# Skill mixture of experts, layer norm, then routed ternary-weight feed-forward layer

A Trainium2 kernel in raw Bass, and a series of changes to it. Each change is traced through the code, then its result is given.

TensorE first computes the conditioning experts for eight batches. It then works through a list of feed-forward units: shared units over all tokens, tile units over tokens sorted by expert, and dense units that run every expert on the last batch. For each unit TensorE runs `first_layer` into `ps_z`, ScalarE runs `silu` into `s_sb`, TensorE runs `second_layer` into `ps_y`, and VectorE adds the result to `x_tok` or copies it to `y_sb`. GpSimd scatters the normalised tokens to DRAM and gathers the routed results, and SP loads most of the inputs and stores the output batches. The engines are ordered by counting semaphores such as `silu_done`, `y_done`, `y_taken` and `out_ready`, and PSUM banks are reused between phases under counts of the same kind.

## The inputs

The reference program's inputs, by name, type and shape:

~~~text
x: float32 [8, 256, 128]
cond_8: float32 [8, 8]
L0_cond_skill_gate: float32 [8, 128, 512]
L0_cond_skill_up: float32 [8, 128, 512]
L0_cond_skill_down: float32 [8, 512, 128]
L0_cond_shared_gate: float32 [128, 512]
L0_cond_shared_up: float32 [128, 512]
L0_cond_shared_down: float32 [512, 128]
L0_ffn_shared_w1: float32 [256, 128]
L0_ffn_shared_w2: float32 [128, 256]
L0_ffn_expert_w1: float32 [8, 256, 128]
L0_ffn_expert_w2: float32 [8, 128, 256]
L0_ffn_router_w: float32 [8, 128]
L0_ffn_ln_gamma: float32 [128]
L0_ffn_ln_beta: float32 [128]
~~~

## The kernel

This version passes the check below. Parts that the changes do not touch are left out, as marked.

~~~python
from contextlib import ExitStack
import concourse.bass as bass
from concourse import mybir
P = 128
ALU = mybir.AluOpType
ACT = mybir.ActivationFunctionType
F32 = mybir.dt.float32
F16 = mybir.dt.float16
U32 = mybir.dt.uint32
AX = mybir.AxisListType.X
WS = 256.0
LN_EPS = 1e-5
MIN_SCALE = 1e-5
def span(start, size):
    return slice(start, start + size) if isinstance(start, int) else bass.ds(start, size)
def moe_adaln_ffn(nc, x, cond, g_w, u_w, d_w, sg_w, su_w, sd_w, fs1, fs2, fe1, fe2, router, gamma, beta, out):
    B, S, D = x.shape
    E, _, I = g_w.shape
    NE, F, _ = fe1.shape
    assert (B, S, D, E, I, NE, F) == (8, 256, P, 8, 512, 8, 256)
    T = B * S
    BT = 2 * S
    NB = T // BT
    NT = BT // P
    NJ = S // P
    W = 3 * I
    SH = E
    NF = NE + 1
    FC = F // P
    K2 = 2
    F2_DVE = 6
    DOWN_LAG = 3
    SHQ = 2 * B
    NQ = SHQ + 4 * B
    PARTS = [(0, NT), (NT, NT), (2 * NT, NT), (3 * NT, NJ), (3 * NT + NJ, NJ)]
    TT = NB * NT
    NG = 2
    G0 = [0, 2 * NT]
    GN = [2 * NT, NT + NJ]
    GP = [2, 4]
    GT = [n + NE - 1 for n in GN]
    DN = TT - NJ
    TILE_UNITS = [(0, 0, 4), (0, 4, 4), (0, 8, 4), (0, 12, 3), (1, 0, 4), (1, 4, 3), (1, 7, 3), (1, 10, 3)]
    assert all(sum(n for g, _, n in TILE_UNITS if g == h) == GT[h] for h in range(NG))
    UNITS = ([("shared", n) for n in range(NB)] + [("dense", 0)]
             + [("tiles", j) for j in range(len(TILE_UNITS))] + [("dense", d) for d in range(1, NE // 2)])
    LAST_SHARED = UNITS.index(("shared", NB - 1))
    SPLITS = [u for u, (kind, _) in enumerate(UNITS) if kind != "dense"]
    RING = [u for u in SPLITS if u != LAST_SHARED]
    sorted_dram = [nc.dram_tensor(f"sorted_scratch{g}", (GT[g] * P, D), F32, kind="Internal").ap() for g in range(NG)]
    routed_dram = [nc.dram_tensor(f"routed_scratch{g}", (GT[g] * P, D), F32, kind="Internal").ap() for g in range(NG)]
    with ExitStack() as ctx:
        def sb(name, shape, dt=F32):
            return ctx.enter_context(nc.sbuf_tensor(name, shape, dt))
        def sem(name):
            return ctx.enter_context(nc.semaphore(name))
# ... lines 57 to 77 left out
        SH_SLOT = 4
        SLOTS = [3] + [e // 2 + 1 if e % 2 else e // 2 - 1 for e in range(1, E)]
# ... lines 80 to 147 left out
        def bank(name):
            return ctx.enter_context(nc.psum_tensor(name, [P, 512], F32))
        ps_gate = [bank("ps_gate0"), bank("ps_gate1")]
        ps_up = [bank("ps_up0"), bank("ps_up1")]
        ps_out = [bank("ps_out0"), bank("ps_out1")]
        ps_a = bank("ps_a")
        ps_b = bank("ps_b")
        x_bank = [ps_a, ps_b, ps_a, ps_b]
        ps_z = [ps_gate[0], ps_up[0]]
        ps_y = [ps_gate[1], ps_up[1]]
        ps_hT = ps_out
        t1_bank = [ps_a, ps_a, ps_a, ps_a, ps_out[0]]
        t2_bank = [ps_b, ps_b, ps_b, ps_b, ps_a]
        x_in = [sem(f"x_in{n}") for n in range(NB)]
        shared_in = [sem(f"shared_in{n}") for n in range(3)]
        expert_in = [sem("expert_in_even"), sem("expert_in_odd")]
        cond_in = sem("cond_in")
        small_in = sem("small_in")
        ffn_in = sem("ffn_in")
# ... lines 167 to 240 left out
        def w_cols(e, part, col):
            return span(e * (2 * W) + (part * W + col), P)
        def raw_cols(slot, part):
            return region[:, span(slot * W + part * I, I)]
        def raw_down(slot):
            return raw_cols(slot, 2).rearrange("p (c d) -> p c d", d=D)
        def w_hi(e, col, size):
            return span(e * (2 * W) + col, size)
        def w_lo(e, col, size):
            return span(e * (2 * W) + (W + col), size)
        def spread(ap, n):
            return ap.unsqueeze(2).broadcast_to([P, ap.shape[1], n])
        def over_rows(ap, n):
            return ap.unsqueeze(1).broadcast_to([P, n, ap.shape[1]])
        def alo_of(Q):
            return (alo_pool, Q + 1) if Q < SHQ else (alo_dve, Q - SHQ + 1)
        def part_cols(part):
            first, tiles = PARTS[part]
            return [(first + t, slice((first + t) % NT * P, ((first + t) % NT + 1) * P)) for t in range(tiles)]
        def unit_rows(j):
            _, first, tiles = TILE_UNITS[j]
            return slice(first * P, (first + tiles) * P)
        def group_units(g):
            return [j for j, (h, _, _) in enumerate(TILE_UNITS) if h == g]
        def hx_of(u):
            return hx_last if u == LAST_SHARED or UNITS[u][0] == "dense" else hx16[RING.index(u) % 2]
        def split_no(u):
            return SPLITS.index(u if UNITS[u][0] != "dense" else LAST_SHARED)
        @block.sync
        def _(sp):
            def load_x(n):
                sp.dma_start(x_tok[:, n * BT:(n + 1) * BT].rearrange("p (b r) -> p b r", b=2),
                             x[2 * n:2 * n + 2].rearrange("b (p j) d -> p b (j d)", j=NJ)).then_inc(x_in[n], 16)
            def load_expert(e):
                slot, done = SLOTS[e], expert_in[e % 2]
                if e >= 2:
                    sp.wait_ge(done, 48 * (e // 2))
                users = [at for at in range(e) if SLOTS[at] == slot]
                if slot == SH_SLOT or users:
                    sp.wait_ge(wlo_done, max(users[-1] + 2, 3) if users else 1)
                sp.dma_start(raw_cols(slot, 0), g_w[e]).then_inc(done, 16)
                sp.dma_start(raw_cols(slot, 1), u_w[e]).then_inc(done, 16)
                sp.dma_start(raw_down(slot), d_w[e].rearrange("(c p) d -> p c d", p=P)).then_inc(done, 16)
            load_x(0)
            sp.dma_start(raw_cols(SH_SLOT, 1), su_w).then_inc(shared_in[1], 16)
            load_expert(0)
            load_x(1)
            sp.dma_start(raw_down(SH_SLOT), sd_w.rearrange("(c p) d -> p c d", p=P)).then_inc(shared_in[2], 16)
            load_x(2)
            load_x(3)
            load_expert(1)
            sp.dma_start(router_sb[:, :], router).then_inc(small_in, 16)
            sp.dma_start(gamma_sb[:, :], gamma.rearrange("(p a) -> p a", a=1)).then_inc(small_in, 16)
            sp.dma_start(beta_sb[:, :], beta.rearrange("(p a) -> p a", a=1)).then_inc(small_in, 16)
            for e in range(2, E):
                load_expert(e)
                if e == 3:
                    sp.dma_start(f1_raw[:, 0:F].rearrange("p (c d) -> p c d", d=D),
                                 fs1.rearrange("(c p) d -> p c d", p=P)).then_inc(ffn_in, 16)
                    sp.dma_start(f2_raw[:, 0:F], fs2).then_inc(ffn_in, 16)
                if e == 4:
                    sp.dma_start(f1_raw[:, F:].rearrange("p (c d) -> p c d", d=D),
                                 fe1.rearrange("e (c p) d -> p (e c) d", p=P)).then_inc(ffn_in, 16)
                if e == 6:
                    sp.dma_start(f2_raw[:, F:].rearrange("p (e f) -> p e f", f=F),
                                 fe2.rearrange("e d f -> d e f")).then_inc(ffn_in, 16)
            sp.wait_ge(const_done, 1)
            for g in range(NG):
                sp.dma_start(sorted_dram[g].rearrange("(i p) d -> p i d", p=P),
                             over_rows(zeros[:, :], GT[g])).then_inc(cleared, 16)
            sp.wait_ge(wlo_done, E + 1)
            for f in range(NF):
                sp.wait_ge(tern_done, f + 1)
                for c in range(FC):
                    cols = slice(f * F + c * P, f * F + (c + 1) * P)
                    sp.dma_start(tern1T[:, cols], tern1[:, cols], transpose=True).then_inc(tern_in[f > 0], 16)
            for j, (g, _, n) in enumerate(TILE_UNITS):
                sp.wait_ge(scattered[g], 16 * GN[g])
                if j >= 4:
                    sp.wait_ge(ht_done, j - 3)
                sp.dma_start(hs_sb[j % 4][:, 0:n, :],
                             sorted_dram[g][unit_rows(j)].rearrange("(i p) d -> p i d", p=P)).then_inc(hs_in[j % 4], 16)
            def store(first, n, count):
                sp.wait_ge(out_ready, count)
                sp.dma_start(out[first:first + n].rearrange("b (p j) d -> p b (j d)", j=NJ),
                             x_tok[:, first * S:(first + n) * S].rearrange("p (b r) -> p b r", b=n)
                             ).then_inc(out_stored, 16)
            store(0, 2, 1)
            store(2, 2, 2)
            store(B - 1, 1, 3)
            store(4, 2, 4)
            store(B - 2, 1, 5)
            sp.wait_ge(out_stored, 16 * 5)
        @block.tensor
        def _(pe):
            def gate_up(Q, e):
                half, batch = Q % 2, Q // 2 if Q < SHQ else (Q - SHQ) // 4
                xs = slice(batch * S, (batch + 1) * S)
                for bank_, base, used, done in ((ps_gate[half], 0, gelu_done, gate_done),
# ... lines 340 to 351 left out
            def down(Q, e):
                if Q < SHQ:
                    batch, first, final = Q // 2, Q % 2 == 0, Q % 2 == 1
                    if first and batch >= 2:
                        pe.wait_ge(out_taken, batch - 1)
                    if Q == 0:
                        pe.wait_ge(wlo_done, 1)
                else:
                    batch, first, final = (Q - SHQ) // 4, Q % 4 == 0, Q % 4 == 3
                    if first:
                        pe.wait_ge(out_taken, B + batch - 1)
                alo, count = alo_of(Q)
                pe.wait_ge(alo, count)
                dst = ps_out[batch % 2][:, 0:S]
                for m in range(2):
                    col = 2 * I + (2 * (Q % 2) + m) * P
                    hi, lo = (a16[:, Q % 4, part, m * S:(m + 1) * S] for part in range(2))
                    pe.matmul(dst, w16[:, w_cols(e, 0, col)], hi, start=first and m == 0, stop=False)
                    pe.matmul(dst, w16[:, w_cols(e, 0, col)], lo, start=False, stop=False)
                    last = pe.matmul(dst, w16[:, w_cols(e, 1, col)], hi, start=False, stop=final and m == 1)
                last.then_inc(down_done, 1)
            def x_transpose(n):
# ... lines 374 to 376 left out
                for t in range(NT):
                    last = pe.transpose(x_bank[n][:, t * P:(t + 1) * P],
                                        x_tok[:, (n * NT + t) * P:(n * NT + t + 1) * P], ident[:, :])
                last.then_inc(xt_done, 1)
            def to_tokens(part):
                first, tiles = PARTS[part]
                pe.wait_ge(out_taken, B + (first + tiles) // NJ)
                if part >= 1:
                    pe.wait_ge(norm_done, min(part, 3))
                for _, cols in part_cols(part):
                    last = pe.transpose(t1_bank[part][:, cols], c_sb[:, cols], ident[:, :])
                last.then_inc(t1_done, 1)
            def to_features(part, bank_free, count):
                pe.wait_ge(norm_done, part + 1)
                pe.wait_ge(bank_free, count)
                for t, cols in part_cols(part):
                    last = pe.transpose(t2_bank[part][:, cols], norm[:, t, :], ident[:, :])
                last.then_inc(t2_done, 1)
            def logits(part):
                at = PARTS[part][0] % NT * P
                pe.wait_ge(h_done, part + 1)
                for i, (t, _) in enumerate(part_cols(part)):
                    last = pe.matmul(t2_bank[part][:, at + i * NE:at + (i + 1) * NE], h_all[:, t * P:(t + 1) * P],
                                     routerT[:, :], start=True, stop=True)
                last.then_inc(logits_done, 1)
            def second_weights(k, bank_, bank_free, count):
                pe.wait_ge(bank_free, count)
                for f in range(2 * k, min(2 * k + 2, NF)):
                    if f < F2_DVE:
                        pe.wait_ge(wq_dve, f + 1)
                    else:
                        pe.wait_ge(wq_pool, f - F2_DVE + 1)
                    for c in range(FC):
                        last = pe.transpose(bank_[:, (f % 2) * F + c * P:(f % 2) * F + (c + 1) * P],
                                            f2_raw[:, f * F + c * P:f * F + (c + 1) * P], ident[:, :])
                last.then_inc(w2t_done, 1)
            def ranks(g):
                pe.wait_ge(chosen_done, GP[g])
                wide = (GN[g] + 1) * NE
                picks = chosen_e[g][:, :, :].rearrange("p t e -> p (t e)")
                pe.matmul(ps_b[:, 0:wide], earlier[:, :], picks, start=True, stop=False)
                for s in range(1, GN[g] + 1):
                    last = pe.matmul(ps_b[:, s * NE:wide], ones[:, :], picks[:, 0:wide - s * NE], start=False,
                                     stop=s == GN[g])
                last.then_inc(rank_done, 1)
            def chosen(m):
                at = (m // 2) * 8 + m % 2
                return pe.value_load(top_i[0:1, at:at + 1], min_val=0, max_val=E - 1)
            pe.wait_ge(const_done, 1)
# ... lines 426 to 435 left out
            pe.wait_ge(small_in, 48)
            pe.transpose(ps_b[:, 0:NE], router_sb[:, :], ident[0:NE, 0:NE]).then_inc(rt_ready, 1)
            pe.wait_ge(pick, 2 * B)
            pe.wait_ge(wlo_done, E + 1)
            experts += [chosen(0)] * 2
            for Q in range(SHQ, NQ):
# ... lines 442 to 449 left out
                if (i, q) == (1, 2):
                    second_weights(0, ps_b, rt_copied, 1)
                if (i, q) == (2, 3):
                    second_weights(1, ps_b, ldif_done, 1)
                if i >= 1 and q == 4:
                    to_tokens(i - 1)
                if (i, q) == (2, 5):
                    second_weights(2, ps_b, w2_done, 2)
                if (i, q) == (3, 4):
                    ranks(0)
                if (i, q) == (3, 7):
                    second_weights(3, ps_b, slots_ready, 1)
                down(Q - DOWN_LAG, experts[Q - DOWN_LAG])
            def sorted_T(j):
                n = TILE_UNITS[j][2]
                pe.wait_ge(hs_in[j % 4], 16 * (j // 4 + 1))
                if j >= 2:
                    pe.wait_ge(ht_taken, j - 1)
                elif j == 1:
                    pe.wait_ge(w2_done, 5)
                else:
                    pe.wait_ge(norm_done, len(PARTS))
                for t in range(n):
                    last = pe.transpose(ps_hT[j % 2][:, t * P:(t + 1) * P], hs_sb[j % 4][:, t, :], ident[:, :])
                last.then_inc(ht_done, 1)
            tile_experts = {}
            def experts_of(j):
                g, first, n = TILE_UNITS[j]
                pe.wait_ge(tiles_ready, g + 1)
                _, tile_experts[j] = nc.values_load_multi_w_load_instructions(
                    tile_e[g][0:1, first:first + n], engines=[mybir.EngineType.PE], min_val=1, max_val=NE,
                    bass_reorder=False)
            def first_layer(u):
                kind, at = UNITS[u]
                hx = hx_of(u)
                pe.wait_ge(hx_done, split_no(u) + 1)
                if kind == "shared":
                    pe.wait_ge(tern_in[0], 16 * FC)
                else:
                    pe.wait_ge(tern_in[1], 16 * FC * NE)
                for k in range(2):
                    if u == 0:
                        pe.wait_ge((gelu_done, prod_done)[k], NQ - 1)
                    else:
                        pe.wait_ge(silu_done, 2 * u + k - 1)
                    if kind == "shared":
                        for part in range(2):
                            last = pe.matmul(ps_z[k][:, :], tern1T[:, k * P:(k + 1) * P], hx[:, part, :],
                                             start=part == 0, stop=part == 1)
                    elif kind == "dense":
                        f = 2 * at + k + 1
                        for c in range(FC):
                            for part in range(2):
                                last = pe.matmul(ps_z[k][:, c * S:(c + 1) * S],
                                                 tern1T[:, f * F + c * P:f * F + (c + 1) * P], hx[:, part, S:2 * S],
                                                 start=part == 0, stop=part == 1)
                    else:
                        for t in range(2 * k, min(2 * k + 2, TILE_UNITS[at][2])):
                            for c in range(FC):
                                w = tern1T[:, bass.ds(tile_experts[at][t] * F + c * P, P)]
                                col = (t % 2) * F + c * P
                                for part in range(2):
                                    last = pe.matmul(ps_z[k][:, col:col + P], w, hx[:, part, t * P:(t + 1) * P],
                                                     start=part == 0, stop=part == 1)
                    last.then_inc(z_done, 1)
            def second_layer(u):
                kind, at = UNITS[u]
                pe.wait_ge(w2_done, 1 if kind == "shared" else 5)
                if u < 2:
                    pe.wait_ge((gelu_done, prod_done)[u], NQ)
                else:
                    pe.wait_ge(y_taken, u - 1)
                pe.wait_ge(silu_done, 2 * u + 2)
                for t in range(TILE_UNITS[at][2] if kind == "tiles" else NT):
                    for c in range(FC):
                        if kind == "shared":
                            s = s_sb[(2 * u + c) % 4][:, t * P:(t + 1) * P]
                            w = w2q[:, c * P:(c + 1) * P]
                        elif kind == "dense":
                            s = s_sb[(2 * u + t // NJ) % 4][:, c * S + t % NJ * P:c * S + (t % NJ + 1) * P]
                            f = 2 * at + t // NJ + 1
                            w = w2q[:, f * F + c * P:f * F + (c + 1) * P]
                        else:
                            col = (t % 2) * F + c * P
                            s = s_sb[(2 * u + t // 2) % 4][:, col:col + P]
                            w = w2q[:, bass.ds(tile_experts[at][t] * F + c * P, P)]
                        last = pe.matmul(ps_y[u % 2][:, t * P:(t + 1) * P], s, w, start=c == 0, stop=c == FC - 1)
                last.then_inc(y_done, 1)
# ... lines 538 to 541 left out
            down(NQ - 2, experts[NQ - 2])
            first_layer(1)
            logits(2)
            down(NQ - 1, experts[NQ - 1])
            second_layer(0)
            to_features(3, ldif_done, 3)
            to_tokens(4)
            second_weights(4, ps_hT[1], out_taken, 2 * B)
            first_layer(2)
            logits(3)
            second_layer(1)
            to_features(4, norm_done, 4)
            ranks(1)
            second_layer(2)
            logits(4)
            experts_of(0)
            first_layer(3)
            first_layer(4)
            second_layer(3)
            sorted_T(0)
            second_layer(4)
            sorted_T(1)
            T0 = UNITS.index(("tiles", 0))
            for j in range(len(TILE_UNITS)):
                first_layer(T0 + j)
                if j + 1 < len(TILE_UNITS):
                    experts_of(j + 1)
                if j + 2 < len(TILE_UNITS):
                    sorted_T(j + 2)
                if j >= 1:
                    second_layer(T0 + j - 1)
            for u in range(T0 + len(TILE_UNITS), len(UNITS)):
                first_layer(u)
                second_layer(u - 1)
            second_layer(len(UNITS) - 1)
        @block.scalar
        def _(act):
            act.dma_start(raw_cols(SH_SLOT, 0), sg_w).then_inc(shared_in[0], 16)
# ... lines 580 to 583 left out
            def shared_hi(part):
                act.wait_ge(shared_in[part], 16)
                act.activation(w16[:, w_hi(SH, part * I, I)], raw_cols(SH_SLOT, part), ACT.Copy,
                               scale=WS).then_inc(whi_done, 1)
            def x_hi(n):
                act.wait_ge(xt_done, n + 1)
                act.activation(x16[:, 0, n * BT:(n + 1) * BT], x_bank[n][:, :], ACT.Copy).then_inc(xhi_done, 1)
            def expert_hi(e, slot, part, done, loads):
                act.wait_ge(expert_in[done], loads)
                act.activation(w16[:, w_hi(e, part * I, I)], raw_cols(slot, part), ACT.Copy,
                               scale=WS).then_inc(whi_done, 1)
# ... lines 595 to 600 left out
            def act_part_hi(Q):
                act.wait_ge(prod_done, Q + 1)
                if Q >= 4:
                    act.wait_ge(down_done, Q - 3)
                act.activation(a16[:, Q % 4, 0, :], a_sb[:, Q % 2, :], ACT.Copy).then_inc(ahi_done, 1)
# ... lines 606 to 629 left out
            def abs_sums(f):
# ... lines 631 to 635 left out
                act.activation(abs_junk[:, F:2 * F], f2_raw[:, f * F:(f + 1) * F], ACT.Abs, scale=1.0 / F,
                               accum_out=sums[:, 3 * f + FC:3 * f + FC + 1]).then_inc(abs_done, 1)
            def second_weights(k, bank_):
                cols = slice(2 * k * F, min(2 * k + 2, NF) * F)
                act.wait_ge(w2t_done, k + 1)
                act.activation(w2q[:, cols], bank_[:, 0:cols.stop - cols.start], ACT.Copy).then_inc(w2_done, 1)
            def normalise(part):
                act.wait_ge(rstd_done, part + 1)
                for t, cols in part_cols(part):
                    last = act.activation(norm[:, t, :], t1_bank[part][:, cols], ACT.Identity,
                                          bias=shift[:, t % NT:t % NT + 1], scale=rstd[:, t % NT:t % NT + 1])
                last.then_inc(norm_done, 1)
            def features(part):
                first, tiles = PARTS[part]
                act.wait_ge(t2_done, part + 1)
                act.activation(h_all[:, first * P:(first + tiles) * P],
                               t2_bank[part][:, first % NT * P:(first % NT + tiles) * P], ACT.Identity, bias=beta_sb[:, :],
                               scale=gamma_sb[:, :]).then_inc(h_done, 1)
            act.wait_ge(small_in, 48)
            act.wait_ge(ffn_in, 64)
            act.wait_ge(rt_ready, 1)
            act.activation(routerT[:, :], ps_b[:, 0:NE], ACT.Copy).then_inc(rt_copied, 1)
            abs_sums(0)
            for Q in range(SHQ, NQ):
# ... lines 660 to 680 left out
            def sorted_features(j):
                n = TILE_UNITS[j][2] * P
                act.wait_ge(ht_done, j + 1)
                if j >= 2:
                    act.wait_ge(hx_done, split_no(UNITS.index(("tiles", j - 2))) + 1)
                act.activation(hsT[j % 2][:, 0:n], ps_hT[j % 2][:, 0:n], ACT.Identity, bias=beta_sb[:, :],
                               scale=gamma_sb[:, :]).then_inc(ht_taken, 1)
            def silu(u):
                kind, at = UNITS[u]
                if u >= 2:
                    act.wait_ge(y_done, u - 1)
                if kind == "tiles":
                    g, first, n = TILE_UNITS[at]
                    act.wait_ge(tile_scales, g + 1)
                for k in range(2):
                    dst = s_sb[(2 * u + k) % 4]
                    act.wait_ge(z_done, 2 * u + k + 1)
                    if kind == "shared":
                        last = act.activation(dst[:, :], ps_z[k][:, :], ACT.Silu, scale=scales[:, k:k + 1])
                    elif kind == "dense":
                        for c in range(FC):
                            f = 2 * at + k + 1
                            last = act.activation(dst[:, c * S:(c + 1) * S], ps_z[k][:, c * S:(c + 1) * S], ACT.Silu,
                                                  scale=scales[:, 3 * f + c:3 * f + c + 1])
                    else:
                        for t in range(2 * k, min(2 * k + 2, n)):
                            for c in range(FC):
                                col = (t % 2) * F + c * P
                                last = act.activation(dst[:, col:col + P], ps_z[k][:, col:col + P], ACT.Silu,
                                                      scale=tile_scale[g][:, c, first + t:first + t + 1])
                    last.then_inc(silu_done, 1)
            def store_routed(j):
                g, _, n = TILE_UNITS[j]
                act.wait_ge(y_taken, UNITS.index(("tiles", j)) + 1)
                act.dma_start(routed_dram[g][unit_rows(j)].rearrange("(i p) d -> p i d", p=P),
                              y_sb[j % 2][:, 0:n, :]).then_inc(y_stored[j % 2], 16)
            act_part_hi(NQ - 1)
            act.wait_ge(thr_done, NF)
            silu(0)
            features(2)
            normalise(3)
            silu(1)
            features(3)
            second_weights(4, ps_hT[1])
            normalise(4)
            silu(2)
            features(4)
            silu(3)
            silu(4)
            act.wait_ge(ldif_done, len(PARTS))
            act.activation(lth[:, :, :], ldif[:, :, :], ACT.Tanh, scale=0.5).then_inc(gate_tanh, 1)
            sorted_features(0)
            sorted_features(1)
            T0 = UNITS.index(("tiles", 0))
            for j in range(len(TILE_UNITS)):
                silu(T0 + j)
                if j + 2 < len(TILE_UNITS):
                    sorted_features(j + 2)
                if j >= 1:
                    store_routed(j - 1)
            silu(T0 + len(TILE_UNITS))
            store_routed(len(TILE_UNITS) - 1)
            for u in range(T0 + len(TILE_UNITS) + 1, len(UNITS)):
                silu(u)
        @block.vector
        def _(dve):
            def weight_lo(e, slot, part):
                return dve.scalar_tensor_tensor(out=w16[:, w_lo(e, part * I, I)], in0=raw_cols(slot, part),
                                                scalar=WS, in1=w16[:, w_hi(e, part * I, I)],
                                                op0=ALU.mult, op1=ALU.subtract)
            def x_lo(n):
                dve.wait_ge(xhi_done, n + 1)
                dve.tensor_tensor(x16[:, 1, n * BT:(n + 1) * BT], x_bank[n][:, :], x16[:, 0, n * BT:(n + 1) * BT],
                                  ALU.subtract).then_inc(xlo_done, 1)
# ... lines 755 to 766 left out
            def product(Q, weight):
                dve.wait_ge(gelu_done, Q + 1)
                dve.wait_ge(gu_done, Q + 1)
                if Q >= 2:
                    alo, count = alo_of(Q - 2)
                    dve.wait_ge(alo, count)
                dve.scalar_tensor_tensor(out=a_sb[:, Q % 2, :], in0=g_sb[:, Q % 2, :], scalar=weight,
                                         in1=ps_up[Q % 2][:, :], op0=ALU.mult, op1=ALU.mult).then_inc(prod_done, 1)
# ... lines 775 to 779 left out
            def take_shared(b):
                dve.wait_ge(down_done, 2 * b + 2)
                dve.tensor_scalar(shared[:, b * S:(b + 1) * S], ps_out[b % 2][:, 0:S], 1.0 / (WS * WS), None,
                                  ALU.mult).then_inc(out_taken, 1)
            for Q in range(SHQ):
                i, q = divmod(Q, 4)
# ... lines 786 to 815 left out
            def take_batch(b):
                n = b // 2
                dve.wait_ge(down_done, SHQ + 4 * b + 4)
                if b % 2 == 0 and n >= 1:
                    dve.wait_ge(t1_done, n)
                dve.scalar_tensor_tensor(out=c_sb[:, (b % 2) * S:(b % 2 + 1) * S], in0=ps_out[b % 2][:, 0:S],
                                         scalar=1.0 / (WS * WS), in1=shared[:, b * S:(b + 1) * S],
                                         op0=ALU.mult, op1=ALU.add).then_inc(out_taken, 1)
            def statistics(part):
                first, tiles = PARTS[part]
                cols = slice(first % NT, first % NT + tiles)
                dve.wait_ge(t1_done, part + 1)
                for t, at in part_cols(part):
                    last = dve.bn_stats(stats[:, t % NT, :], t1_bank[part][:, at])
                last.then_inc(stats_done, 1)
                dve.wait_ge(stats_done, 2 * part + 1)
                for t, _ in part_cols(part):
                    last = dve.bn_aggr(mean_var[:, t % NT, :], stats[:, t % NT, :])
                last.then_inc(stats_done, 1)
                dve.wait_ge(stats_done, 2 * part + 2)
                if part >= 1:
                    dve.wait_ge(rstd_done, min(part, 3))
                dve.tensor_scalar(var_e[:, cols], mean_var[:, cols, 1], LN_EPS, None, ALU.add)
                dve.tensor_scalar(neg_mean[:, cols], mean_var[:, cols, 0], -1.0, None, ALU.mult).then_inc(var_done, 1)
            def choose(part):
                first, n = PARTS[part]
                at = first % NT * P
                lg = t2_bank[part][:, at:at + n * NE].rearrange("p (t e) -> p t e", e=NE)
                mine = ldif[:, first:first + n, :]
                if first >= DN:
                    picks = dense_e[:, :, :]
                else:
                    g = int(first >= G0[1])
                    picks = chosen_e[g][:, first - G0[g]:first - G0[g] + n, :]
                dve.wait_ge(logits_done, part + 1)
                dve.tensor_reduce(lmax[:, 0:n], lg, AX, ALU.max).then_inc(lmax_done, 1)
                dve.wait_ge(lmax_done, part + 1)
                dve.tensor_tensor(mine, lg, spread(lmax[:, 0:n], NE), ALU.subtract).then_inc(ldif_done, 1)
                dve.wait_ge(ldif_done, part + 1)
                dve.scalar_tensor_tensor(out=score[:, 0:n, :], in0=mine, scalar=0.0, in1=rank_desc[:, 0:n, :],
                                         op0=ALU.is_ge, op1=ALU.mult).then_inc(score_done, 1)
                dve.wait_ge(score_done, part + 1)
                dve.tensor_reduce(smax[:, 0:n], score[:, 0:n, :], AX, ALU.max).then_inc(smax_done, 1)
                dve.wait_ge(smax_done, part + 1)
                dve.tensor_tensor(picks, score[:, 0:n, :], spread(smax[:, 0:n], NE),
                                  ALU.is_equal).then_inc(chosen_done, 1)
            SS = 10
            def sort(g):
                n = GN[g]
                picks = chosen_e[g][:, 0:n, :]
                rank = ps_b[:, 0:n * NE].rearrange("p (t e) -> p t e", e=NE)
                count = ps_b[:, n * NE:(n + 1) * NE]
                dve.wait_ge(sort_const, 1)
                dve.wait_ge(rank_done, g + 1)
                dve.tensor_tensor(over[:, :, 0:n], spread(count, n), tile_start[:, :, 0:n],
                                  ALU.is_gt).then_inc(sstep, 1)
                dve.wait_ge(sstep, SS * g + 1)
                dve.tensor_reduce(n_tiles[:, :], over[:, :, 0:n], AX, ALU.add).then_inc(sstep, 1)
                dve.wait_ge(sstep, SS * g + 2)
                dve.tensor_tensor(n_below[:, :, :], over_rows(n_tiles[:, :], NE), below_e[:, :, :],
                                  ALU.mult).then_inc(sstep, 1)
                dve.wait_ge(sstep, SS * g + 3)
                dve.tensor_reduce(first_tile[:, :], n_below[:, :, :], AX, ALU.add).then_inc(sstep, 1)
                dve.wait_ge(sstep, SS * g + 4)
                dve.tensor_tensor(end_tile[:, :], first_tile[:, :], n_tiles[:, :], ALU.add)
                dve.scalar_tensor_tensor(out=place[:, 0:n, :], in0=over_rows(first_tile[:, :], n), scalar=float(P),
                                         in1=rank, op0=ALU.mult, op1=ALU.add).then_inc(sstep, 1)
                dve.wait_ge(sstep, SS * g + 5)
                dve.tensor_tensor(place[:, 0:n, :], place[:, 0:n, :], picks, ALU.mult).then_inc(sstep, 1)
                dve.wait_ge(sstep, SS * g + 6)
                dve.tensor_reduce(slot_f[:, 0:n], place[:, 0:n, :], AX, ALU.add).then_inc(sstep, 1)
                dve.wait_ge(sstep, SS * g + 7)
                dve.tensor_scalar(slot_u[g][:, :], slot_f[:, 0:n], 0.0, None, ALU.add).then_inc(slots_ready, 1)
# ... lines 889 to 909 left out
            def split(u):
                kind, at = UNITS[u]
                dst, no = hx_of(u), split_no(u)
                if kind == "shared":
                    n, src = BT, h_all[:, at * BT:(at + 1) * BT]
                    dve.wait_ge(h_done, len(PARTS) if u == LAST_SHARED else at + 1)
                else:
                    n = TILE_UNITS[at][2] * P
                    src = hsT[at % 2][:, 0:n]
                    dve.wait_ge(ht_taken, at + 1)
                if u in RING and RING.index(u) >= 2:
                    dve.wait_ge(z_done, 2 * RING[RING.index(u) - 2] + 2)
                dve.tensor_copy(dst[:, 0, 0:n], src).then_inc(hx_hi, 1)
                dve.wait_ge(hx_hi, no + 1)
                dve.tensor_tensor(dst[:, 1, 0:n], src, dst[:, 0, 0:n], ALU.subtract).then_inc(hx_done, 1)
            def add_shared(u):
                n = UNITS[u][1]
                mine = x_tok[:, n * BT:(n + 1) * BT]
                dve.wait_ge(y_done, u + 1)
                dve.tensor_tensor(mine, ps_y[u % 2][:, :], mine, ALU.add).then_inc(y_taken, 1)
            def take_routed(u):
                j = UNITS[u][1]
                n = TILE_UNITS[j][2]
                dve.wait_ge(y_done, u + 1)
                if j >= 2:
                    dve.wait_ge(y_stored[j % 2], 16 * (j // 2))
                dve.tensor_copy(y_sb[j % 2][:, 0:n, :].rearrange("p i d -> p (i d)"),
                                ps_y[u % 2][:, 0:n * P]).then_inc(y_taken, 1)
            def add_dense(u):
                d = UNITS[u][1]
                dve.wait_ge(gates_done, 1)
                dve.wait_ge(y_done, u + 1)
                dve.wait_ge(y_taken, u)
                for k in range(2):
                    for t in range(NJ):
                        mine = x_tok[:, (DN + t) * P:(DN + t + 1) * P]
                        y = ps_y[u % 2][:, (k * NJ + t) * P:(k * NJ + t + 1) * P]
                        last = dve.scalar_tensor_tensor(out=mine, in0=y, scalar=gate[:, t, 2 * d + k:2 * d + k + 1],
                                                        in1=mine, op0=ALU.mult, op1=ALU.add)
                    if k == 0:
                        last.then_inc(dense_step, 1)
                        dve.wait_ge(dense_step, d + 1)
                last.then_inc(y_taken, 1)
            def round_second(f):
                two = slice(3 * f + FC, 3 * f + 3)
# ... lines 955 to 1016 left out
            dve.wait_ge(prob_done, 1)
            dve.wait_ge(chosen_done, len(PARTS))
            dve.tensor_tensor(gate[:, :, :], dense_e[:, :, :], spread(prob[:, DN:TT], NE),
                              ALU.mult).then_inc(gates_done, 1)
            def finish(g, first, last_tile):
                dve.wait_ge(gathered[g], 16 * GN[g])
                for t in range(first, last_tile):
                    mine = x_tok[:, t * P:(t + 1) * P]
                    last = dve.scalar_tensor_tensor(out=mine, in0=routed[:, t, :], scalar=prob[:, t:t + 1], in1=mine,
                                                    op0=ALU.mult, op1=ALU.add)
                last.then_inc(out_ready, 1)
            T0 = UNITS.index(("tiles", 0))
            split(T0)
            add_dense(T0 - 1)
            split(T0 + 1)
            for j in range(len(TILE_UNITS)):
                if j + 2 < len(TILE_UNITS):
                    split(T0 + j + 2)
                take_routed(T0 + j)
            u = T0 + len(TILE_UNITS)
            add_dense(u)
            finish(0, 0, NT)
            finish(0, NT, 2 * NT)
            add_dense(u + 1)
            add_dense(u + 2)
            dve.wait_ge(y_taken, len(UNITS))
            dve.sem_inc(out_ready, 1)
            finish(1, 2 * NT, 3 * NT)
            finish(1, 3 * NT, DN)
        @block.gpsimd
        def _(pool):
            pool.memset(ident[:, :], 0.0).then_inc(const_step, 1)
            pool.wait_ge(const_step, 1)
            pool.affine_select(out=ident[:, :], in_=ident[:, :], compare_op=ALU.not_equal, fill=1.0, base=0,
                               pattern=[[-1, P]], channel_multiplier=1).then_inc(const_step, 1)
            pool.wait_ge(const_step, 2)
# ... lines 1053 to 1055 left out
            pool.memset(zeros[:, :], 0.0).then_inc(const_done, 1)
            pool.memset(ones[:, :], 1.0).then_inc(const_step, 1)
            pool.memset(below_e[:, :, :], 1.0).then_inc(const_step, 1)
            for g in range(NG):
# ... lines 1060 to 1107 left out
            def deviation(part):
# ... lines 1109 to 1111 left out
                if part >= 1:
                    pool.wait_ge(norm_done, min(part, 3))
                pool.tensor_tensor(rstd[:, cols], var_e[:, cols], neg_half[:, cols], ALU.pow).then_inc(pow_done, 1)
                pool.wait_ge(pow_done, part + 1)
                pool.tensor_tensor(shift[:, cols], neg_mean[:, cols], rstd[:, cols], ALU.mult).then_inc(rstd_done, 1)
            def scatter(g, t):
                pool.indirect_dma_start(out=sorted_dram[g],
                                        out_offset=bass.IndirectOffsetOnAxis(ap=slot_u[g][:, t:t + 1], axis=0),
                                        in_=norm[:, G0[g] + t, :], in_offset=None).then_inc(scattered[g], 16)
            def gather(g):
                for r in range(2):
# ... lines 1123 to 1137 left out
            pool.wait_ge(slots_ready, 1)
            pool.wait_ge(norm_done, GP[0])
            for t in range(GN[0]):
                scatter(0, t)
# ... lines 1142 to 1144 left out
            pool.wait_ge(slots_ready, 2)
            pool.wait_ge(norm_done, GP[1])
            for t in range(GN[1]):
                scatter(1, t)
            gather(0)
            gather(1)
_INS = ["x", "cond_8", "L0_cond_skill_gate", "L0_cond_skill_up", "L0_cond_skill_down", "L0_cond_shared_gate",
        "L0_cond_shared_up", "L0_cond_shared_down", "L0_ffn_shared_w1", "L0_ffn_shared_w2", "L0_ffn_expert_w1",
        "L0_ffn_expert_w2", "L0_ffn_router_w", "L0_ffn_ln_gamma", "L0_ffn_ln_beta"]
def kernel(**inputs):
# ... lines 1155 to 1159 left out
    for name in _INS:
        a = np.ascontiguousarray(inputs[name])
        arrays[f"in_{name}"] = a
        args.append(nc.dram_tensor(f"in_{name}", a.shape, mybir.dt.from_np(a.dtype), kind="ExternalInput").ap())
    out = nc.dram_tensor("out", arrays["in_x"].shape, F32, kind="ExternalOutput").ap()
# ... lines 1165 to 1168 left out
~~~

## The check

Each version is built for the chip and then run in the instruction-level simulator with its race detector on. The run must end, and the outputs must be finite and agree with the reference within bounds. A version can fail by a data race (a PSUM bank conflict among them), a semaphore race, a deadlock, NaN or inf, wrong values, a read of memory that it has not written, or a refusal by the build. The simulator fills memory that was never written with NaN and refuses most reads of bytes that still belong to an earlier tile.

## Change 1, to the kernel above

~~~diff
--- before.py
+++ after.py
@@ -466,9 +466,9 @@
                 if j >= 2:
                     pe.wait_ge(ht_taken, j - 1)
                 elif j == 1:
+                    pe.wait_ge(out_taken, 2 * B)
+                else:
                     pe.wait_ge(w2_done, 5)
-                else:
-                    pe.wait_ge(norm_done, len(PARTS))
                 for t in range(n):
                     last = pe.transpose(ps_hT[j % 2][:, t * P:(t + 1) * P], hs_sb[j % 4][:, t, :], ident[:, :])
                 last.then_inc(ht_done, 1)
~~~

The change gives `sorted_T(0)` the wait on `w2_done` at 5 in place of `norm_done`, and gives `sorted_T(1)` a wait on `out_taken` at `2 * B`. Two things are to be checked: whether `normalise(4)` has finished reading `ps_out[0]` before `sorted_T(0)` writes it, and whether the ScalarE `second_weights(4, ps_hT[1])` has finished its read before `sorted_T(1)` writes that bank.

`ps_hT = ps_out`, so `sorted_T(0)` writes `ps_out[0]`. The last reader of that bank is `normalise(4)`, through `t1_bank[4]`, and its last activation raises `norm_done` to 5. TensorE's stream runs `to_features(4, norm_done, 4)` ahead of `sorted_T(0)`, and the first line of that function is `pe.wait_ge(norm_done, part + 1)`, which is 5. TensorE cannot reach `sorted_T(0)` before that read is complete, so the dropped wait repeated one already passed. The new wait can be met, because ScalarE calls `second_weights(4, ps_hT[1])` just before `normalise(4)`.

`sorted_T(1)` writes `ps_out[1]`. ScalarE's read of it in `second_weights(4, ps_hT[1])` makes the fifth increment of `w2_done`. `sorted_T(0)` awaits that count, and `second_layer(4)`, a dense unit, awaits 5 again. Both stand ahead of `sorted_T(1)` in TensorE's stream. VectorE's reads of the bank are counted by `out_taken`, whose total is 8 + 8 = 16, the count now awaited. Both banks are free of readers when they are written.

Verdict: it passes the check.

Result: the version passed the check.

## Change 2, to the kernel above

~~~diff
--- before.py
+++ after.py
@@ -42,8 +42,11 @@
     DN = TT - NJ
     TILE_UNITS = [(0, 0, 4), (0, 4, 4), (0, 8, 4), (0, 12, 3), (1, 0, 4), (1, 4, 3), (1, 7, 3), (1, 10, 3)]
     assert all(sum(n for g, _, n in TILE_UNITS if g == h) == GT[h] for h in range(NG))
-    UNITS = ([("shared", n) for n in range(NB)] + [("dense", 0)]
-             + [("tiles", j) for j in range(len(TILE_UNITS))] + [("dense", d) for d in range(1, NE // 2)])
+    ND0 = 1
+    UNITS = ([("shared", n) for n in range(NB)] + [("dense", d) for d in range(ND0)]
+             + [("tiles", j) for j in range(len(TILE_UNITS))] + [("dense", d) for d in range(ND0, NE // 2)])
+    T0 = UNITS.index(("tiles", 0))
+    T1 = T0 + len(TILE_UNITS)
     LAST_SHARED = UNITS.index(("shared", NB - 1))
     SPLITS = [u for u, (kind, _) in enumerate(UNITS) if kind != "dense"]
     RING = [u for u in SPLITS if u != LAST_SHARED]
@@ -320,16 +323,16 @@
                     sp.wait_ge(ht_done, j - 3)
                 sp.dma_start(hs_sb[j % 4][:, 0:n, :],
                              sorted_dram[g][unit_rows(j)].rearrange("(i p) d -> p i d", p=P)).then_inc(hs_in[j % 4], 16)
-            def store(first, n, count):
-                sp.wait_ge(out_ready, count)
+            def store(first, n, ready, count):
+                sp.wait_ge(ready, count)
                 sp.dma_start(out[first:first + n].rearrange("b (p j) d -> p b (j d)", j=NJ),
                              x_tok[:, first * S:(first + n) * S].rearrange("p (b r) -> p b r", b=n)
                              ).then_inc(out_stored, 16)
-            store(0, 2, 1)
-            store(2, 2, 2)
-            store(B - 1, 1, 3)
-            store(4, 2, 4)
-            store(B - 2, 1, 5)
+            store(0, 2, out_ready, 1)
+            store(2, 2, out_ready, 2)
+            store(B - 1, 1, y_taken, len(UNITS) if T1 < len(UNITS) else T0)
+            store(4, 2, out_ready, 3)
+            store(B - 2, 1, out_ready, 4)
             sp.wait_ge(out_stored, 16 * 5)
         @block.tensor
         def _(pe):
@@ -558,10 +561,12 @@
             first_layer(3)
             first_layer(4)
             second_layer(3)
+            for u in range(4, T0 - 1):
+                first_layer(u + 1)
+                second_layer(u)
             sorted_T(0)
-            second_layer(4)
+            second_layer(T0 - 1)
             sorted_T(1)
-            T0 = UNITS.index(("tiles", 0))
             for j in range(len(TILE_UNITS)):
                 first_layer(T0 + j)
                 if j + 1 < len(TILE_UNITS):
@@ -729,19 +734,22 @@
             silu(4)
             act.wait_ge(ldif_done, len(PARTS))
             act.activation(lth[:, :, :], ldif[:, :, :], ACT.Tanh, scale=0.5).then_inc(gate_tanh, 1)
+            for u in range(5, T0):
+                silu(u)
             sorted_features(0)
             sorted_features(1)
-            T0 = UNITS.index(("tiles", 0))
             for j in range(len(TILE_UNITS)):
                 silu(T0 + j)
                 if j + 2 < len(TILE_UNITS):
                     sorted_features(j + 2)
                 if j >= 1:
                     store_routed(j - 1)
-            silu(T0 + len(TILE_UNITS))
-            store_routed(len(TILE_UNITS) - 1)
-            for u in range(T0 + len(TILE_UNITS) + 1, len(UNITS)):
+            for u in range(T1, len(UNITS)):
                 silu(u)
+                if u == T1:
+                    store_routed(len(TILE_UNITS) - 1)
+            if T1 == len(UNITS):
+                store_routed(len(TILE_UNITS) - 1)
         @block.vector
         def _(dve):
             def weight_lo(e, slot, part):
@@ -1025,7 +1033,8 @@
                     last = dve.scalar_tensor_tensor(out=mine, in0=routed[:, t, :], scalar=prob[:, t:t + 1], in1=mine,
                                                     op0=ALU.mult, op1=ALU.add)
                 last.then_inc(out_ready, 1)
-            T0 = UNITS.index(("tiles", 0))
+            for u in range(4, T0 - 1):
+                add_dense(u)
             split(T0)
             add_dense(T0 - 1)
             split(T0 + 1)
@@ -1033,14 +1042,12 @@
                 if j + 2 < len(TILE_UNITS):
                     split(T0 + j + 2)
                 take_routed(T0 + j)
-            u = T0 + len(TILE_UNITS)
-            add_dense(u)
+            if T1 < len(UNITS):
+                add_dense(T1)
             finish(0, 0, NT)
             finish(0, NT, 2 * NT)
-            add_dense(u + 1)
-            add_dense(u + 2)
-            dve.wait_ge(y_taken, len(UNITS))
-            dve.sem_inc(out_ready, 1)
+            for u in range(T1 + 1, len(UNITS)):
+                add_dense(u)
             finish(1, 2 * NT, 3 * NT)
             finish(1, 3 * NT, DN)
         @block.gpsimd
~~~

The change parametrises the number of dense units ahead of the tile units as `ND0`, set to 1, and makes the store of batch `B - 1` wait on `y_taken`. Two things are to be checked: whether `y_taken` reaches the awaited count only after the last `add_dense` has written `x_tok`, and whether each remaining `out_ready` count matches the `finish` call that its `store` needs.

With `ND0 = 1`, `UNITS` holds four shared, one dense, eight tile and three dense units. That is 16 entries, with `T0` at 5 and `T1` at 13, so the store of batch 7 waits for `y_taken` at 16. It reads tiles 14 and 15 of `x_tok`, which `add_dense` updates from `DN` = 14 on. Every unit adds one to `y_taken`. The last call, `add_dense(15)`, waits for `y_taken` at 15 and carries its own increment on its last write of tile 15. Count 16 exists only after that write.

`out_ready` is now raised only by the four `finish` calls, which VectorE runs over tiles 0–3, 4–7, 8–11 and 12–13. A batch has `NJ` = 2 tiles. The stores at counts 1, 2, 3 and 4 read batches 0–1, 2–3, 4–5 and 6, which are the same tiles in the same order. The wait that VectorE loses ahead of `finish(1, ...)` leaves those rows ordered, since `add_dense(15)` has already awaited 15, beyond all four shared units.

Verdict: it passes the check.

Result: the version passed the check.

## Change 3, on top of change 2

~~~diff
--- before.py
+++ after.py
@@ -323,16 +323,16 @@
                     sp.wait_ge(ht_done, j - 3)
                 sp.dma_start(hs_sb[j % 4][:, 0:n, :],
                              sorted_dram[g][unit_rows(j)].rearrange("(i p) d -> p i d", p=P)).then_inc(hs_in[j % 4], 16)
-            def store(first, n, ready, count):
-                sp.wait_ge(ready, count)
+            def store(first, n, count):
+                sp.wait_ge(out_ready, count)
                 sp.dma_start(out[first:first + n].rearrange("b (p j) d -> p b (j d)", j=NJ),
                              x_tok[:, first * S:(first + n) * S].rearrange("p (b r) -> p b r", b=n)
                              ).then_inc(out_stored, 16)
-            store(0, 2, out_ready, 1)
-            store(2, 2, out_ready, 2)
-            store(B - 1, 1, y_taken, len(UNITS) if T1 < len(UNITS) else T0)
-            store(4, 2, out_ready, 3)
-            store(B - 2, 1, out_ready, 4)
+            store(0, 2, 1)
+            store(2, 2, 2)
+            store(B - 1, 1, 3)
+            store(4, 2, 4)
+            store(B - 2, 1, 5)
             sp.wait_ge(out_stored, 16 * 5)
         @block.tensor
         def _(pe):
@@ -575,7 +575,7 @@
                     sorted_T(j + 2)
                 if j >= 1:
                     second_layer(T0 + j - 1)
-            for u in range(T0 + len(TILE_UNITS), len(UNITS)):
+            for u in range(T1, len(UNITS)):
                 first_layer(u)
                 second_layer(u - 1)
             second_layer(len(UNITS) - 1)
@@ -1033,8 +1033,7 @@
                     last = dve.scalar_tensor_tensor(out=mine, in0=routed[:, t, :], scalar=prob[:, t:t + 1], in1=mine,
                                                     op0=ALU.mult, op1=ALU.add)
                 last.then_inc(out_ready, 1)
-            for u in range(4, T0 - 1):
-                add_dense(u)
+            T0 = UNITS.index(("tiles", 0))
             split(T0)
             add_dense(T0 - 1)
             split(T0 + 1)
@@ -1048,6 +1047,8 @@
             finish(0, NT, 2 * NT)
             for u in range(T1 + 1, len(UNITS)):
                 add_dense(u)
+            dve.wait_ge(y_taken, len(UNITS))
+            dve.sem_inc(out_ready, 1)
             finish(1, 2 * NT, 3 * NT)
             finish(1, 3 * NT, DN)
         @block.gpsimd
~~~

The change has all stores wait on `out_ready` again, restores the explicit `dve.sem_inc(out_ready, 1)`, and drops VectorE's loop over early dense units. Two things are to be checked: whether the five `out_ready` increments occur in the order that the `store` counts assume, and whether VectorE still calls `add_dense` once for every dense unit with `ND0 = 1`.

VectorE's stream raises `out_ready` in `finish(0, 0, NT)`, `finish(0, NT, 2 * NT)`, the `dve.sem_inc`, and the two `finish(1, ...)` calls. The `sem_inc` is no engine write, so its place depends on the wait before it, `y_taken` at 16. `add_dense(15)` awaits 15 and supplies the sixteenth itself. With `T1` = 13, the loop `range(T1 + 1, len(UNITS))` runs units 14 and 15 after both `finish(0, ...)` calls. The Trainium skill's PSUM page states that the VectorE queue is strict FIFO, so count 16 comes after both `finish(0, ...)` increments, and the `sem_inc` is the third. The last two `finish` calls are issued after it and make 4 and 5. Stores 1 to 5 read batches 0–1, 2–3, 7, 4–5 and 6, which match.

The dropped loop was `range(4, T0 - 1)`, and with `T0` = 5 it is empty. What remains is `add_dense(T0 - 1)` for unit 4, `add_dense(T1)` for 13, and the loop for 14 and 15. Those are the four dense units, once each.

Verdict: it passes the check.

Result: the version passed the check.

## Change 4, on top of change 2

~~~diff
--- before.py
+++ after.py
@@ -42,7 +42,7 @@
     DN = TT - NJ
     TILE_UNITS = [(0, 0, 4), (0, 4, 4), (0, 8, 4), (0, 12, 3), (1, 0, 4), (1, 4, 3), (1, 7, 3), (1, 10, 3)]
     assert all(sum(n for g, _, n in TILE_UNITS if g == h) == GT[h] for h in range(NG))
-    ND0 = 1
+    ND0 = 4
     UNITS = ([("shared", n) for n in range(NB)] + [("dense", d) for d in range(ND0)]
              + [("tiles", j) for j in range(len(TILE_UNITS))] + [("dense", d) for d in range(ND0, NE // 2)])
     T0 = UNITS.index(("tiles", 0))
@@ -575,7 +575,7 @@
                     sorted_T(j + 2)
                 if j >= 1:
                     second_layer(T0 + j - 1)
-            for u in range(T0 + len(TILE_UNITS), len(UNITS)):
+            for u in range(T1, len(UNITS)):
                 first_layer(u)
                 second_layer(u - 1)
             second_layer(len(UNITS) - 1)
~~~

The change sets `ND0` to 4, so that all dense units precede the tile units, and starts TensorE's final loop at `T1`. Two things are to be checked: whether `first_layer`, `silu`, `second_layer` and `add_dense` cover units 5 to 7 in orders whose waits can all be met, and whether `y_taken` at `T0` implies that `x_tok` for batch `B - 1` is complete.

`ND0 = 4` gives shared units 0–3, dense 4–7 and tiles 8–15, so `T0` is 8 and `T1` is 16. TensorE's loop runs `first_layer` for 5, 6, 7, each followed by `second_layer` for 4, 5, 6, and `second_layer(7)` follows `sorted_T(0)`. ScalarE runs `silu` for 5 to 7, and VectorE runs `add_dense` for 4 to 6, `split(8)`, then `add_dense(7)`.

For unit u, `first_layer` needs `silu_done` up to 2u, from `silu(u - 1)`. `silu(u)` needs `y_done` at u - 1, from `second_layer(u - 2)`. `second_layer(u)` needs `y_taken` at u - 1, from the taker of unit u - 2. Each wait points at an earlier call. `split(8)` needs `sorted_features(0)`, which needs `sorted_T(0)`, and that stands ahead of `second_layer(7)`. No circle forms. The loops from `T1` are empty, and `if T1 == len(UNITS)` issues the last `store_routed`.

SP awaits `y_taken` at 8. `add_dense(7)` awaits 7 and puts the eighth on its last write of tile 15. The later `take_routed` calls write `y_sb`, and `finish` stops before tile `DN` = 14, so batch 7 is complete.

Verdict: it passes the check.

Result: the version passed the check.

## Change 5, on top of change 1

~~~diff
--- before.py
+++ after.py
@@ -156,8 +156,7 @@
         ps_z = [ps_gate[0], ps_up[0]]
         ps_y = [ps_gate[1], ps_up[1]]
         ps_hT = ps_out
-        t1_bank = [ps_a, ps_a, ps_a, ps_a, ps_out[0]]
-        t2_bank = [ps_b, ps_b, ps_b, ps_b, ps_a]
+        ranks_at = [ps_b[:, :], ps_b[:, P:NJ * P]]
         x_in = [sem(f"x_in{n}") for n in range(NB)]
         shared_in = [sem(f"shared_in{n}") for n in range(3)]
         expert_in = [sem("expert_in_even"), sem("expert_in_odd")]
@@ -384,19 +383,19 @@
                 if part >= 1:
                     pe.wait_ge(norm_done, min(part, 3))
                 for _, cols in part_cols(part):
-                    last = pe.transpose(t1_bank[part][:, cols], c_sb[:, cols], ident[:, :])
+                    last = pe.transpose(ps_a[:, cols], c_sb[:, cols], ident[:, :])
                 last.then_inc(t1_done, 1)
             def to_features(part, bank_free, count):
                 pe.wait_ge(norm_done, part + 1)
                 pe.wait_ge(bank_free, count)
                 for t, cols in part_cols(part):
-                    last = pe.transpose(t2_bank[part][:, cols], norm[:, t, :], ident[:, :])
+                    last = pe.transpose(ps_b[:, cols], norm[:, t, :], ident[:, :])
                 last.then_inc(t2_done, 1)
             def logits(part):
                 at = PARTS[part][0] % NT * P
                 pe.wait_ge(h_done, part + 1)
                 for i, (t, _) in enumerate(part_cols(part)):
-                    last = pe.matmul(t2_bank[part][:, at + i * NE:at + (i + 1) * NE], h_all[:, t * P:(t + 1) * P],
+                    last = pe.matmul(ps_b[:, at + i * NE:at + (i + 1) * NE], h_all[:, t * P:(t + 1) * P],
                                      routerT[:, :], start=True, stop=True)
                 last.then_inc(logits_done, 1)
             def second_weights(k, bank_, bank_free, count):
@@ -410,13 +409,13 @@
                         last = pe.transpose(bank_[:, (f % 2) * F + c * P:(f % 2) * F + (c + 1) * P],
                                             f2_raw[:, f * F + c * P:f * F + (c + 1) * P], ident[:, :])
                 last.then_inc(w2t_done, 1)
-            def ranks(g):
+            def ranks(g, dst):
                 pe.wait_ge(chosen_done, GP[g])
                 wide = (GN[g] + 1) * NE
                 picks = chosen_e[g][:, :, :].rearrange("p t e -> p (t e)")
-                pe.matmul(ps_b[:, 0:wide], earlier[:, :], picks, start=True, stop=False)
+                pe.matmul(dst[:, 0:wide], earlier[:, :], picks, start=True, stop=False)
                 for s in range(1, GN[g] + 1):
-                    last = pe.matmul(ps_b[:, s * NE:wide], ones[:, :], picks[:, 0:wide - s * NE], start=False,
+                    last = pe.matmul(dst[:, s * NE:wide], ones[:, :], picks[:, 0:wide - s * NE], start=False,
                                      stop=s == GN[g])
                 last.then_inc(rank_done, 1)
             def chosen(m):
@@ -456,7 +455,7 @@
                 if (i, q) == (2, 5):
                     second_weights(2, ps_b, w2_done, 2)
                 if (i, q) == (3, 4):
-                    ranks(0)
+                    ranks(0, ranks_at[0])
                 if (i, q) == (3, 7):
                     second_weights(3, ps_b, slots_ready, 1)
                 down(Q - DOWN_LAG, experts[Q - DOWN_LAG])
@@ -546,12 +545,12 @@
             second_layer(0)
             to_features(3, ldif_done, 3)
             to_tokens(4)
-            second_weights(4, ps_hT[1], out_taken, 2 * B)
+            second_weights(4, ps_hT[0], out_taken, 2 * B - 1)
             first_layer(2)
             logits(3)
             second_layer(1)
-            to_features(4, norm_done, 4)
-            ranks(1)
+            to_features(4, h_done, 3)
+            ranks(1, ranks_at[1])
             second_layer(2)
             logits(4)
             experts_of(0)
@@ -642,14 +641,14 @@
             def normalise(part):
                 act.wait_ge(rstd_done, part + 1)
                 for t, cols in part_cols(part):
-                    last = act.activation(norm[:, t, :], t1_bank[part][:, cols], ACT.Identity,
+                    last = act.activation(norm[:, t, :], ps_a[:, cols], ACT.Identity,
                                           bias=shift[:, t % NT:t % NT + 1], scale=rstd[:, t % NT:t % NT + 1])
                 last.then_inc(norm_done, 1)
             def features(part):
                 first, tiles = PARTS[part]
                 act.wait_ge(t2_done, part + 1)
                 act.activation(h_all[:, first * P:(first + tiles) * P],
-                               t2_bank[part][:, first % NT * P:(first % NT + tiles) * P], ACT.Identity, bias=beta_sb[:, :],
+                               ps_b[:, first % NT * P:(first % NT + tiles) * P], ACT.Identity, bias=beta_sb[:, :],
                                scale=gamma_sb[:, :]).then_inc(h_done, 1)
             act.wait_ge(small_in, 48)
             act.wait_ge(ffn_in, 64)
@@ -721,7 +720,7 @@
             normalise(3)
             silu(1)
             features(3)
-            second_weights(4, ps_hT[1])
+            second_weights(4, ps_hT[0])
             normalise(4)
             silu(2)
             features(4)
@@ -826,7 +825,7 @@
                 cols = slice(first % NT, first % NT + tiles)
                 dve.wait_ge(t1_done, part + 1)
                 for t, at in part_cols(part):
-                    last = dve.bn_stats(stats[:, t % NT, :], t1_bank[part][:, at])
+                    last = dve.bn_stats(stats[:, t % NT, :], ps_a[:, at])
                 last.then_inc(stats_done, 1)
                 dve.wait_ge(stats_done, 2 * part + 1)
                 for t, _ in part_cols(part):
@@ -840,7 +839,7 @@
             def choose(part):
                 first, n = PARTS[part]
                 at = first % NT * P
-                lg = t2_bank[part][:, at:at + n * NE].rearrange("p (t e) -> p t e", e=NE)
+                lg = ps_b[:, at:at + n * NE].rearrange("p (t e) -> p t e", e=NE)
                 mine = ldif[:, first:first + n, :]
                 if first >= DN:
                     picks = dense_e[:, :, :]
@@ -863,8 +862,8 @@
             def sort(g):
                 n = GN[g]
                 picks = chosen_e[g][:, 0:n, :]
-                rank = ps_b[:, 0:n * NE].rearrange("p (t e) -> p t e", e=NE)
-                count = ps_b[:, n * NE:(n + 1) * NE]
+                rank = ranks_at[g][:, 0:n * NE].rearrange("p (t e) -> p t e", e=NE)
+                count = ranks_at[g][:, n * NE:(n + 1) * NE]
                 dve.wait_ge(sort_const, 1)
                 dve.wait_ge(rank_done, g + 1)
                 dve.tensor_tensor(over[:, :, 0:n], spread(count, n), tile_start[:, :, 0:n],
~~~

The change keeps token and feature transposes in `ps_a` and `ps_b` for every part, moves `ranks(1)` to `ps_b[:, P:NJ * P]`, and moves `second_weights(4)` to `ps_hT[0]`. Two things are to be checked: whether parts 3 and 4, their logits and `ranks(1)` never overwrite unread `ps_a` or `ps_b` data, and whether waits on `ps_hT[0]` and `ps_hT[1]` cover their previous readers.

`to_tokens(4)` writes `ps_a` after `to_features(3, ldif_done, 3)` has awaited `norm_done` at 4, so `normalise(3)` has left that bank. In `ps_b`, `logits(3)` writes columns 0–15, and VectorE's `choose(3)` reads them twice: in a `tensor_reduce`, then in the subtract that makes `ldif_done` 4. `to_features(4, h_done, 3)` next transposes into columns 256–511 of the same bank. After `logits(3)` TensorE awaits only the `w2_done`, `prod_done` and `silu_done` of `second_layer(1)`, then `norm_done` at 5 and `h_done` at 3. `logits(3)` itself needed `h_done` at 4, and `norm_done` 5 descends from `to_tokens(4)`, issued before `logits(3)`, through VectorE's `statistics(4)`, which awaits nothing that `choose(3)` raises. No wait counts the subtract. VectorE's calls here are left out; unless `choose(3)` stands ahead of `statistics(4)` there, the transpose can write `ps_b` during that read. The Trainium skill's PSUM page calls this a collision even on disjoint columns.

`ranks(1)` holds a second fault, whatever that order: it writes `ps_b` without awaiting `h_done` at 5, while `features(4)` reads that bank. It stands after `to_features(4)`, so the first fault is met first.

`ps_hT[0]` and `ps_hT[1]` are covered by `w2_done` at 5 and `out_taken` at 16.

Verdict: it fails with a data race.

Result: the version failed with a data race.

~~~text
PsumBankConflict: PSUM bank conflict (core 0): PE WRITE(ps_b) and the earlier DVE READ(ps_b) both use PSUM bank 7, partitions 0-31, and nothing orders them: the earlier instruction is DVE instruction #247 and engine PE is only synchronized with DVE instructions through #244. Two engines may not access one 2048-byte PSUM bank within the same 32-partition quadrant at the same time, reads included and whether or not their bytes overlap (here partitions 0-127 on DVE and 0-127 on PE): the bank is one single-ported RAM per partition and the hardware does not arbitrate. On trn2 the NEFF runs to completion and NRT reports TRAINIUM_NC_ERROR_TYPE_PSUM_COLLISION (NRT_EXEC_COMPLETED_WITH_ERR, code 1004), a colliding read can return corrupted data and a colliding Activation or DVE write is mostly dropped; measured for every pairing of a PE write, an Activation read or write and a DVE read or write in one block, clean across quadrants and across banks. Order the two with a semaphore wait, or put them on different banks. (neuron-cc's scheduler fences such pairs, in a pass concourse does not run; Tile serializes the accesses to each PSUM bank.)
[cut]
~~~
